# A change to a kernel

A Trainium2 kernel in raw Bass. Each change is traced through the code before it is run; then its result is given, and at the end why.

## The inputs

From the reference program:

~~~python
kernel_name = 'mk_lm_tower_d1_tok_ids1024_r4_afb59c'
~~~

The reference program's inputs, by name, type and shape:

~~~text
x: int32 [8, 512]
L0_tok_embeddings: float32 [8000, 256]
L0_attn_Wk: float32 [256, 256]
L0_attn_bk: float32 [256]
L0_attn_Wq: float32 [256, 256]
L0_attn_bq: float32 [256]
L0_attn_Wv: float32 [256, 256]
L0_attn_bv: float32 [256]
L0_attn_Wbeta: float32 [16, 256]
L0_attn_bbeta: float32 [16]
L0_attn_conv_k: float32 [256, 4]
L0_attn_conv_q: float32 [256, 4]
L0_attn_conv_v: float32 [256, 4]
L0_attn_rms_w: float32 [16]
L0_attn_Wout: float32 [256, 256]
L0_attn_bout: float32 [256]
L0_ffn_router_DE: float32 [256, 8]
L0_ffn_w_in_shared_FD: float32 [512, 256]
L0_ffn_w_out_shared_DF: float32 [256, 512]
L0_ffn_w_swiglu_FD: float32 [512, 256]
L0_ffn_w_in_eDF: float32 [8, 256, 512]
L0_ffn_w_swiglu_eDF: float32 [8, 256, 512]
L0_ffn_w_out_eFD: float32 [8, 512, 256]
~~~

## The kernel

This version passes the check below. Parts that the changes do not touch are left out, as marked.

~~~python
from contextlib import ExitStack
import numpy as np
import concourse.bass as bass
from concourse import mybir
P = 128
B, L, D = 8, 512, 256
H, DH = 16, 16
C = 32
TILES = L // P
NT = B * TILES
CH = P // C
KH = D // P
# ... lines 13 to 16 left out
HP = H // 2
NC_BATCH = L // C
GROUP = P // C
HQ = H // 4
TOP = 2
SLOTS = TOP * B * L // P + E - 1
ROW = 2 * C
WIDE = D + 4
# ... lines 25 to 37 left out
    def wait(self, n=None):
        self.eng.wait_ge(self.sem, self.base + (self.n if n is None else n) + 1)
def consts():
# ... lines 41 to 43 left out
    def add(name, a):
# ... lines 45 to 49 left out
    add("ident", np.eye(P))
    add("before", p[:, None] < p[None, :])
    add("ones", np.ones((P, P)))
    add("slot", np.broadcast_to(np.arange(SLOTS) * P, (P, SLOTS)))
    add("zeros_nt", np.zeros((P, NT)))
    add("experts", np.broadcast_to(np.arange(E), (P, E)))
    add("token", (GROUP * (np.arange(NT)[None, :] // NC_BATCH) + p[:, None] // C) * L
        + (np.arange(NT)[None, :] % NC_BATCH) * C + p[:, None] % C)
    add("no_token", NT * P + (4 * p[:, None] + np.arange(4)[None, :]) % P)
    where["kept"] = (0, at)
    add("parity", np.stack([(p // DH) % 2 == k for k in range(2)], 1))
# ... lines 61 to 65 left out
    add("average", np.stack([m, m], 2))
    n = np.arange(TILES)[None, :] * P + p[:, None] + 1.0
    add("tri_before", tri(n - 1))
    add("q_scale", np.where(p[:, None] % C < DH, 1.0, -1.0 / tri(np.arange(L) + 1.0)[None, :]))
    add("own_head", (p[:, None] // C) == (np.arange(4 * DH)[None, :] // DH))
    add("rms_eps", np.full((P, 1), 1e-6))
    add("ln_eps", np.full((P, 1), 1e-5))
    add("keep_y", np.where(p[:, None] % C < DH, 1.0, 0.0))
# ... lines 74 to 76 left out
    for u in range(2):
        for m in range(KH):
            fwd[:, u, m, :] = row[None, :] == (H * u + (m * P + p[:, None]) // DH)
            for t in range(TILES):
                back[:, t, u, m, :] = p[:, None] == (32 * t + H * u + (m * P + p[None, :]) // DH)
    add("to_heads", fwd)
    add("to_channels", back)
    where["all"] = (0, at)
    return np.concatenate(parts, 1).astype(np.float32), where
# ... lines 86 to 98 stand in the diff
    xn_dram = nc.dram_tensor("ffn_input_dram", [NT, P, D], F32, kind="Internal").ap()
    with ExitStack() as top:
        def sb(ctx, name, shape, dt=F32):
            return ctx.enter_context(nc.sbuf_tensor(name, shape, dt))
        def ps(ctx, name, shape):
            return ctx.enter_context(nc.psum_tensor(name, shape, F32))
        def sem(ctx, name):
            return ctx.enter_context(nc.semaphore(name))
        h = sb(top, "h", [P, NT, D])
# ... lines 108 to 117 left out
        tail = ExitStack()
        nx = [sb(tail, f"nx{i}", [P, C, 2, C]) for i in range(2)]
        xt = [sb(tail, f"xt{i}", [P, C, 2, C]) for i in range(2)]
        prod = sb(tail, "prod", [P, C // 2 * 2 * C // 2])
        s_nx = tail.enter_context(nc.semaphore("gram_loaded"))
        s_unit = tail.enter_context(nc.semaphore("unit_ready"))
        s_sub = tail.enter_context(nc.semaphore("vector_chain_inverse"))
        s_inv = tail.enter_context(nc.semaphore("inverse_ready"))
        s_xst = tail.enter_context(nc.semaphore("inverse_stored"))
        HALVES = 2 * (C - 1)
        EARLY = 44
        def half_step(dve, b, x):
            i, m, w = x // 2, C - 1 - x // 2, x // 2 + 1
            pr = prod[:, 0:m * 2 * w].rearrange("p (k e j) -> p k e j", e=2, j=w)
            kept = xt[b % 2][:, 0:m, :, m:C]
# ... lines 133 to 139 left out
            if x % 2 == 0:
                ins = dve.tensor_tensor(pr, nx[b % 2][:, m, :, 0:m].rearrange("p e k -> p k e").unsqueeze(3).to_broadcast([P, m, 2, w]),
                                        xt[b % 2][:, m, :, m:C].unsqueeze(1).to_broadcast([P, m, 2, w]), ALU.mult)
            else:
                ins = dve.tensor_tensor(kept, kept, pr, ALU.add)
            if x < HALVES - 1:
                ins.then_inc(s_sub, 1)
            else:
# ... lines 148 to 158 stand in the diff
        xbd = sb(tail, "xbd", [P, CH, H, C])
        sbd = sb(tail, "sbd", [P, CH, H, C])
# ... lines 161 to 178 stand in the diff
        def tok(c):
            return slice(c * C, (c + 1) * C)
        def load_x(sp, r):
            b, t = r // TILES, r % TILES
            if r:
# ... lines 184 to 193 stand in the diff
            b, t = r // TILES, r % TILES
            if r:
                sp.wait_ge(T["scored"], r)
            for c in range(CH):
                sp.dma_start(sbd[tok(c), c].rearrange("p h i -> p (h i)"), sT_dram[b, t * P + c * C:t * P + (c + 1) * C]
# ... lines 199 to 237 stand in the diff
            if r:
                pe.wait_ge(T["syz_ready"], r)
                pe.wait_ge(T["sy_ready"], r)
                if alone:
                    pe.wait_ge(T["inner_ready"], r)
            for n in range(HQ):
                for f in range(4):
                    ins = pe.matmul(bank[C * f:C * f + C, n * P:(n + 1) * P], bv_i[r % 2][:, 4 * n + f, :], xbd[:, :, 4 * n + f, :],
                                    start=True, stop=True)
            ins.then_inc(T["solved"], 1)
        def turn_yz(pe, r, bank, alone):
            pe.wait_ge(T["yz_ch_ready"], r + 1)
            if alone:
                pe.wait_ge(T["y_ready"], r + 1)
            if r:
                pe.wait_ge(T["inner_ready"], r)
            for n in range(HQ):
                ins = pe.transpose(bank[:, n * P:(n + 1) * P], yz_ch[:, n, :], ident)
            ins.then_inc(T["yz_turned"], 1)
        def apply_scores(pe, r, bank, alone):
            pe.wait_ge(T["yz_ready"], r + 1)
            pe.wait_ge(T["y_ready"], r + 1)
            if alone:
                pe.wait_ge(T["z_ready"], r + 1)
            pe.wait_ge(s_s_in, 16 * CH * (r + 1))
            for n in range(HQ):
                for f in range(4):
                    ins = pe.matmul(bank[C * f:C * f + C, n * P:(n + 1) * P], yz_tok[:, 4 * n + f, :], sbd[:, :, 4 * n + f, :],
                                    start=True, stop=True)
            ins.then_inc(T["scored"], 1)
        def turn_syz(pe, r, bank, alone):
# ... lines 269 to 272 left out
            for n in range(HQ):
                ins = pe.transpose(bank[:, n * P:(n + 1) * P], syz_ch[:, n, :], ident)
            ins.then_inc(T["syz_turned"], 1)
        def solved_out(act, r, bank):
            act.wait_ge(T["solved"], r + 1)
            if r:
# ... lines 279 to 286 stand in the diff
            if r:
                act.wait_ge(T["scored"], r)
            act.copy(yz_tok[:].rearrange("p h x -> p (h x)"), bank[:]).then_inc(T["yz_ready"], 1)
            if r >= 2:
                act.wait_ge(s_zo_st[r % 2], 16 * (r // 2))
            act.copy(zo_out[r % 2][:, 0], bank[:].rearrange("p (h w d) -> p h w d", w=2, d=DH)[:, :, 1, :]).then_inc(T["z_ready"], 1)
        def scored_out(act, r, bank):
# ... lines 294 to 296 left out
            act.copy(syz_ch[:].rearrange("p n l -> p (n l)"), bank[:]).then_inc(T["syz_ready"], 1)
            if r >= 2:
                act.wait_ge(T["q_ready"], r - 1)
            act.activation(sy_out[r % 2][:].rearrange("p c n i -> p n c i"), bank[:].rearrange("p (n c i) -> p n c i", n=HQ, c=CH),
                           ACT.Copy, scale=table("keep_y")).then_inc(T["sy_ready"], 1)
        def inner_out(act, r, bank):
            act.wait_ge(T["syz_turned"], r + 1)
            act.copy(zo_out[r % 2][:, 1], bank[:].rearrange("p (h w d) -> p h w d", w=2, d=DH)[:, :, 1, :]).then_inc(T["inner_ready"], 1)
        with ExitStack() as ctx:
            RING = 3
            h_in = sb(ctx, "h_in", [P, RING, TILES, D])
            ids_sb = sb(ctx, "ids_sb", [P, NT], I32)
            wqkv_sb = sb(ctx, "wqkv_sb", [P, KH, 3, D])
            wbeta_sb = sb(ctx, "wbeta_sb", [P, KH, H])
# ... lines 311 to 313 left out
            bbeta_sb = sb(ctx, "bbeta_sb", [P, H])
            xhat = sb(ctx, "xhat", [P, TILES, D])
# ... lines 316 to 319 left out
            xT = sb(ctx, "xT", [P, KH, L])
            raw = sb(ctx, "raw", [P, 3, KH, L + TAPS - 1])
            cv = sb(ctx, "cv", [P, 3, KH, L])
            norm = sb(ctx, "norm", [P, P])
            rnorm = norm
            th = sb(ctx, "th", [P, TILES, H])
            kT = sb(ctx, "kT", [P, KH, L])
            qT = sb(ctx, "qT", [P, KH, L])
            kqM = sb(ctx, "kqM", [P, KH, 2, 2, L])
            sq = kqM[:, :, 1].rearrange("p m n l -> p n m l")
            lin = sb(ctx, "lin", [P, TILES, H])
            eta = sb(ctx, "eta", [P, TILES, H])
            neta = sb(ctx, "neta", [P, TILES, H])
            spare = h[:].rearrange("p n d -> p (n d)").rearrange("p (k x) -> p k x", k=4)
            kk = spare[:, 0].rearrange("p (t h w d) -> p t h w d", t=TILES, w=2, d=DH)
            v_tok = sb(ctx, "v_tok", [P, TILES, D])
            bv = spare[:, 1].rearrange("p (t h w d) -> p t h w d", t=TILES, w=2, d=DH)
            ng = spare[:, 2].rearrange("p (t g x) -> p t g x", t=TILES, x=ROW)
            sT = spare[:, 3].rearrange("p (t g x) -> p t g x", t=TILES, x=ROW)
            zero = xt[1][:].rearrange("p k e i -> p (k e i)")[:, 0:4 * WIDE].rearrange("p (g d) -> p g d", g=4)
            p_i = [ps(ctx, f"p_item{i}", [P, L]) for i in range(2)]
            p_p = [ps(ctx, f"p_p{i}", [P, L]) for i in range(2)]
            p_g = ps(ctx, "p_g", [P, 4, 2, 2, 2 * ROW])
# ... lines 343 to 387 left out
            with nc.Block() as block:
                @block.sync
                def _(sp):
# ... lines 391 to 395 left out
                    sp.dma_start(out[NT], zero[:, 0, 0:D]).then_inc(s_slots, 16)
                    with sp.Fori(0, (SLOTS + 1) // 4) as n:
                        sp.dma_start(xs_dram[bass.ds(n * (4 * P), 4 * P), :].rearrange("(p g) d -> p g d", g=4),
                                     zero).then_inc(s_slots, 16)
# ... lines 400 to 423 stand in the diff
                                sp.dma_start(n_dram[b, :, t * P:(t + 1) * P, :].rearrange("g p x -> p g x"),
                                             ng[:, t]).then_inc(s_ngst, 16)
                            if half == 0:
                                sp.wait_ge(s_bv, b * 4 + 4)
# ... lines 428 to 443 stand in the diff
                    pool.memset(zero, 0.0).then_inc(s_zero0, 1)
                    pool.wait_ge(s_ids, 16)
                    def embed(b):
# ... lines 447 to 461 left out
                    pool.tensor_copy(zero[:, :, D:D + 1].bitcast(I32),
                                     table("no_token").unsqueeze(2)).then_inc(s_zero0, 1)
                    def unit(b):
# ... lines 465 to 471 stand in the diff
                        for e in range(2):
                            ins = pool.memset(flat[:, e * C:e * C + (C - 1) * (ROW + 1) + 1:ROW + 1], 1.0)
                        ins.then_inc(s_unit, 1)
                    for big in (xbd, sbd):
                        pool.memset(big[:], 0.0).then_inc(T["zeroed"], 1)
                    for b in range(B):
                        if RING <= b + 2 < B:
                            embed(b + 2)
                        if b >= AHEAD:
                            for k in range(TILES):
                                sum_queries(pool, TILES * (b - AHEAD) + k)
                        unit(b)
                @block.tensor
                def _(pe):
# ... lines 486 to 494 left out
                    def beta(b):
# ... lines 496 to 498 left out
                        for t in range(TILES):
                            for k in range(KH):
                                ins = pe.matmul(p_n[0][:, t * H:(t + 1) * H], xT[:, k, t * P:(t + 1) * P],
# ... lines 502 to 544 left out
                    def gram(b, half):
# ... lines 546 to 552 left out
                        for t in range(2 * half, 2 * half + 2):
                            for c in range(CH):
                                tok = slice(t * P + c * C, t * P + (c + 1) * C)
                                for g in range(HP):
                                    r = slice(32 * (g % 4), 32 * (g % 4) + 32)
                                    ins = pe.matmul(p_g[c * C:(c + 1) * C, g % 4, t % 2, g // 4, :], kT[r, g // 4, tok],
                                                    kqM[r, g // 4, :, :, tok].rearrange("p w e i -> p (w e) i"), start=True, stop=True)
                        ins.then_inc(s_gram, 1)
                    def item(b, k, step, bank):
                        if b >= AHEAD:
                            step(pe, TILES * (b - AHEAD) + k, p_i[bank], False)
# ... lines 564 to 599 left out
                def _(act):
# ... lines 601 to 604 left out
                    def item(b, k, step, bank):
                        if b >= AHEAD:
                            step(act, TILES * (b - AHEAD) + k, p_i[bank])
# ... lines 608 to 610 left out
                    for b in range(B):
# ... lines 612 to 664 left out
                        for k in range(KH):
                            for e in range(2):
                                act.activation(kqM[:, k, 1, e, :], qT[:, k, :], ACT.Copy,
                                               scale=table("parity")[:, e:e + 1]).then_inc(s_qm, 1)
                        if b:
                            act.wait_ge(s_st, b * STORES)
                        for u in range(2):
                            act.wait_ge(s_ktr, b * 2 + u + 1)
                            act.copy(kk[:, 2 * u:2 * u + 2, :, 0, :].rearrange("p t h d -> p (t h) d"),
                                     p_p[u][:].rearrange("p (x d) -> p x d", d=DH)).then_inc(s_kt, 1)
                            for t in range(2 * u, 2 * u + 2):
                                act.activation(kk[:, t, :, 1, :], p_p[u][:, (t % 2) * D:(t % 2 + 1) * D].rearrange("p (h d) -> p h d", d=DH),
# ... lines 677 to 683 left out
                def _(dve):
# ... lines 685 to 714 left out
                    def tap(b, n, j):
# ... lines 716 to 721 left out
                        ins = dve.scalar_tensor_tensor(cv[:, p, m, :], raw[:, p, m, j:j + L], conv_sb[:, p, m, j:j + 1],
                                                       cv[:, p, m, :], ALU.mult, ALU.add)
# ... lines 724 to 727 left out
                    def beta_times(b, what, u):
                        t = slice(2 * u, 2 * u + 2)
                        dve.wait_ge((s_kt, s_vt)[what], b * 2 + u + 1)
                        src = (kk[:, t, :, 0, :], v_tok[:, t, :].rearrange("p t (h d) -> p t h d", d=DH))[what]
                        dve.tensor_tensor(bv[:, t, :, what, :].rearrange("p t h d -> p (t h) d"),
                                          src.rearrange("p t h d -> p (t h) d"),
                                          (neta, eta)[what][:, t, :].rearrange("p t h -> p (t h)").unsqueeze(2).to_broadcast([P, 2 * H, DH]),
# ... lines 735 to 739 left out
                    for b in range(B):
                        for n in range(6):
# ... lines 742 to 744 left out
                            if n == 1:
                                dve.wait_ge(s_bps, b + 1)
                                dve.tensor_tensor(lin[:], p_n[0][:, 0:TILES * H].rearrange("p (t h) -> p t h", t=TILES),
                                                  bbeta_sb[:].unsqueeze(1).to_broadcast([P, TILES, H]), ALU.add).then_inc(s_lin, 1)
# ... lines 749 to 751 left out
                        link.did(dve.tensor_scalar(norm[:], norm[:], 1e-6, None, ALU.add))
# ... lines 753 to 755 left out
                        dve.tensor_scalar(eta[:], th[:], 0.5, 0.5, ALU.mult, ALU.add).then_inc(s_etas, 1)
                        dve.tensor_scalar(neta[:], th[:], -0.5, -0.5, ALU.mult, ALU.add).then_inc(s_etas, 1)
                        solve(b - 1, 0, 4)
                        dve.wait_ge(s_etas, 2 * b + 2)
                        if b:
                            dve.wait_ge(s_st, b * STORES)
# ... lines 762 to 764 left out
                        for n in range(4):
                            dst = (kT, qT)[n // KH]
# ... lines 767 to 780 left out
                        for half in range(2):
                            dve.wait_ge(s_gram, b * 2 + half + 1)
                            for t in range(2 * half, 2 * half + 2):
                                x = 22 + 18 * half + 2 * (t % 2)
                                dve.tensor_tensor(ng[:, t].rearrange("p (n g) (e j) -> p n g e j", g=4, e=2),
                                                  p_g[:, :, t % 2, :, 0:ROW].rearrange("p g n (e j) -> p n g e j", e=2),
# ... lines 787 to 789 left out
                                dve.tensor_tensor(sT[:, t].rearrange("p (n g) x -> p n g x", g=4),
                                                  p_g[:, :, t % 2, :, ROW:].rearrange("p g n x -> p n g x"),
                                                  table("average")[:, t * ROW:(t + 1) * ROW].unsqueeze(1).unsqueeze(1).to_broadcast(
                                                      [P, 2, 4, ROW]), ALU.mult).then_inc(s_sT, 1)
# ... lines 794 to 798 left out
        with ExitStack() as ctx:
            def pair_of(name, shape):
                return [sb(ctx, f"{name}{q}", shape) for q in range(2)]
            wout_in = sb(ctx, "wout_in", [P, KH, D])
            wout_sb = sb(ctx, "wout_sb", [P, KH, D])
            router_sb = sb(ctx, "router_sb", [P, KH, E])
            rms_sb = sb(ctx, "rms_sb", [P, 1])
# ... lines 806 to 813 stand in the diff
            osq = pair_of("osq", [P, D])
            o_sum = pair_of("o_sum", [P, H])
            o_rms = pair_of("o_rms", [P, H])
            o_scale = pair_of("o_scale", [P, H])
            o_n = pair_of("o_n", [P, D])
            oT = pair_of("oT", [P, KH, P])
            stats = pair_of("stats_b", [P, 6])
            mv = pair_of("mv_b", [P, 2])
            rstd = pair_of("rstd_b", [P, 1])
            std = pair_of("std_b", [P, 1])
            xn = pair_of("xn", [P, D])
            xnT = pair_of("xnT", [P, KH, P])
            score = pair_of("score", [P, E])
            best = pair_of("best", [P, 8])
            best_at = [a[:].bitcast(U32) for a in pair_of("best_at", [P, 8])]
            best_f = pair_of("best_f", [P, TOP])
            p_w = ps(ctx, "p_w", [P, GROUP, 2 * D])
            p_ux = ps(ctx, "p_u_turn_x", [P, 2, D])
            p_u, p_xn = p_ux[:, 0], p_ux[:, 1].rearrange("p (k l) -> p k l", k=KH)
            p_o = ps(ctx, "p_o", [P, D])
            p_x = ps(ctx, "p_turn", [P, KH, P])
            p_xf = p_x[:].rearrange("p k l -> p (k l)")
            p_i = ps(ctx, "p_item", [P, L])
# ... lines 837 to 845 stand in the diff
                "scored", "score_copied", "chain")}
            step_of = {IN_A + k: k for k in range(4)}
            step_of |= {IN_A + 4 + k: 5 + k for k in range(4)}
            step_of |= {IN_A + 8 + k: 12 + k for k in range(4)}
            item_in = {s: r for r, s in step_of.items()}
            BREAK = IN_A + 7
            def chunk(s):
                return s % NC_BATCH
            def states(s):
                return s // NC_BATCH * (NC_BATCH - 1) + min(chunk(s) + 1, NC_BATCH - 1)
            def k_loads(s):
                return sum(1 for e in range(s % 2, s + 1, 2) if chunk(e) < NC_BATCH - 1)
            def q_loads(s):
                return sum(1 for e in range(s % 2, s + 1, 2) if chunk(e))
            def lane(n):
                return slice(n * C, (n + 1) * C)
            with nc.Block() as block:
                @block.sync
                def _(sp):
                    for dst, src in ((wout_in[:], wout), (router_sb[:], router), (rms_sb[:], rms), (bout_sb[:], bout),
                                     (ids_sb[:], ids_lane)):
                        sp.dma_start(dst, src).then_inc(s_weights, 16)
                    def load_step(s):
# ... lines 869 to 908 stand in the diff
                    def gather(n):
                        pool.indirect_dma_start(h[:, n, :], None, emb, bass.IndirectOffsetOnAxis(ids_sb[:, n:n + 1].bitcast(U32), 0),
                                                bounds_check=VOCAB - 1, oob_is_err=False).then_inc(s_lane[n % 4], 16)
                    def add_bias(n):
                        pool.wait_ge(s_lane[n % 4], 16 * (n // 4 + 1))
                        pool.tensor_tensor(h[:, n, :], h[:, n, :], bout_sb[:], ALU.add).then_inc(s_hb, 1)
# ... lines 915 to 927 left out
                def _(pe):
                    def take_z(s):
                        pe.wait_ge(s_zo[s % 2], 16 * (s // 2 + 1))
# ... lines 931 to 933 left out
                            pe.wait_ge(S["xnT_ready"], s - 2)
                        ins = pe.matmul(p_u, ident, zo[s % 2][:, 0], start=True, stop=(chunk(s) == 0), skip_group_check=True)
                        if chunk(s) == 0:
                            ins.then_inc(S["u_summed"], 1)
# ... lines 938 to 948 stand in the diff
                        if s:
                            pe.wait_ge(S["o_ready"], s)
                        pe.wait_ge(s_zo[s % 2], 16 * (s // 2 + 1))
                        ins = pe.matmul(p_o[:], ident, zo[s % 2][:, 1], start=True, stop=(chunk(s) == 0), skip_group_check=True)
                        if chunk(s) == 0:
                            ins.then_inc(S["o_summed"], 1)
# ... lines 955 to 964 stand in the diff
                        if chunk(s) == NC_BATCH - 1:
                            return
                        pe.wait_ge(S["u_ready"], s + 1)
                        pe.wait_ge(s_kk[s % 2], 16 * k_loads(s))
                        if s:
                            pe.wait_ge(S["state_ready"], 2 * states(s - 1))
                        for n in range(HQ):
                            for b in range(GROUP):
                                ins = pe.matmul(p_w[:, b, n * 4 * DH:(n + 1) * 4 * DH], kk[s % 2][lane(b), n, :],
                                                u[s % 2][lane(b), n * 4 * DH:(n + 1) * 4 * DH],
# ... lines 975 to 1034 left out
                def _(act):
                    def u_out(s):
# ... lines 1037 to 1039 left out
                        act.copy(u[s % 2][:], p_u).then_inc(S["u_ready"], 1)
# ... lines 1041 to 1045 left out
                    def square(s):
                        act.wait_ge(S["o_summed"], s + 1)
                        if s >= 2:
                            act.wait_ge(S["o_ready"], s - 1)
                        act.activation(osq[s % 2][:], p_o[:], ACT.Square).then_inc(S["o_squared"], 1)
                    def head_sqrt(s):
# ... lines 1052 to 1055 left out
                        act.activation(o_rms[i][:], o_sum[i][:], ACT.Sqrt, bias=table("rms_eps"), scale=1.0 / DH
# ... lines 1057 to 1063 left out
                    def store_xn(s):
                        act.wait_ge(S["xn_ready"], s + 1)
                        act.dma_start(xn_dram[s], xn[s % 2][:]).then_inc(s_xn_out[s % 2], 16)
                    def xnT_out(s):
                        act.wait_ge(S["xn_turned"], s + 1)
                        if s >= 2:
                            act.wait_ge(s_xnT_out[s % 2], 16 * (s // 2))
                            act.wait_ge(S["scored"], s - 1)
                        act.copy(xnT[s % 2][:], p_xn).then_inc(S["xnT_ready"], 1)
                    def store_xnT(s):
                        act.wait_ge(S["xnT_ready"], s + 1)
                        act.dma_start(xnT_dram[s // TILES, :, :, s % TILES * P:(s % TILES + 1) * P], xnT[s % 2][:]
                                      ).then_inc(s_xnT_out[s % 2], 16)
# ... lines 1077 to 1103 left out
                    for i in range(2):
                        act.wait_ge(s_xn_out[i], 16 * (NT // 2))
                        act.wait_ge(s_xnT_out[i], 16 * (NT // 2))
                @block.vector
                def _(dve):
# ... lines 1109 to 1112 left out
                    def state_out(s):
                        if chunk(s) == NC_BATCH - 1:
                            return
                        dve.wait_ge(S["w_summed"], states(s))
                        for n in range(0, GROUP, 2):
                            dve.tensor_tensor(state[(s + 1) % 2][:, n:n + 2].rearrange("p b n x -> p b (n x)").rearrange(
                                                  "p b (n x) -> p b n x", n=HQ),
                                              p_w[:, n:n + 2, 0:D].rearrange("p b (n x) -> p b n x", n=HQ),
                                              table("own_head").unsqueeze(1).unsqueeze(1).to_broadcast([P, 2, HQ, 4 * DH]),
                                              ALU.mult).then_inc(S["state_ready"], 1)
                    def head_sum(s):
# ... lines 1124 to 1127 left out
                        dve.tensor_reduce(o_sum[i][:], osq[i][:].rearrange("p (h d) -> p h d", d=DH), AX, ALU.add
                                          ).then_inc(S["o_sum_ready"], 1)
                    def head_norm(s):
# ... lines 1131 to 1136 left out
                        dve.tensor_tensor(o_n[i][:].rearrange("p (h d) -> p h d", d=DH), p_o[:].rearrange("p (h d) -> p h d", d=DH),
                                          o_scale[i][:].unsqueeze(2).to_broadcast([P, H, DH]), ALU.mult).then_inc(S["o_ready"], 1)
                    def residual(s):
# ... lines 1140 to 1142 left out
                        dve.tensor_tensor(h[:, s, :], p_xf, h[:, s, :], ALU.add).then_inc(S["h_ready"], 1)
# ... lines 1144 to 1149 left out
                    def norm(s):
# ... lines 1151 to 1154 left out
                        if s >= 2:
                            dve.wait_ge(s_xn_out[i], 16 * (s // 2))
# ... lines 1157 to 1201 left out
        tail.close()
        early.close()
        with ExitStack() as ctx:
# ... lines 1205 to 1209 left out
            wo = sb(ctx, "wo", [P, E + 1, FK, D])
            xnT = [sb(ctx, f"xnT_c{i}", [P, KH, L]) for i in range(2)]
            x_rows = [sb(ctx, f"x_rows{i}", [P, 2, D]) for i in range(3)]
            rows = [sb(ctx, f"rows{i}", [P, TOP, WIDE]) for i in range(ROWS)]
            silu = [sb(ctx, f"silu{i}", [P, F]) for i in range(2)]
            hid_all = sb(ctx, "hid_all", [P, FK, L])
# ... lines 1216 to 1218 left out
            y_sb = [sb(ctx, f"y_sb{i}", [P, D]) for i in range(2)]
# ... lines 1220 to 1236 left out
            p_y = [ps(ctx, f"p_y{i}", [P, 2, D]) for i in range(2)]
# ... lines 1238 to 1246 left out
            S = {n: sem(ctx, "c_" + n) for n in (
                "counted", "summed", "chain", "routed", "gates_ready", "ids_set", "rows_ready", "mid_summed", "sw_summed",
                "silu_ready", "hid_ready", "y_summed", "y_out", "x_turned", "xT_ready", "hid_turned", "hidT_ready")}
# ... lines 1250 to 1252 left out
            with nc.Block() as block:
                @block.sync
                def _(sp):
# ... lines 1256 to 1287 left out
                    sp.wait_ge(s_out, 16 * GROUP * B)
                    sp.wait_ge(s_acc, 16 * SLOTS)
                @block.tensor
                def _(pe):
# ... lines 1292 to 1314 left out
                    def shared_down(b):
                        if b:
                            pe.wait_ge(S["y_out"], 2 * b)
# ... lines 1318 to 1352 left out
                    def down(s, e):
                        pe.wait_ge(S["hidT_ready"], s + 1)
                        pe.wait_ge(S["y_out"], 2 * B + s - 1)
# ... lines 1356 to 1385 left out
                def _(act):
# ... lines 1387 to 1393 left out
                    def scale_rows(t):
# ... lines 1395 to 1398 left out
                        for k in range(TOP):
                            act.activation(rows[q][:, k, 0:D], x_rows[j % 3][:, t % 2, :], ACT.Copy,
# ... lines 1401 to 1407 left out
                    def start_out(b):
                        act.wait_ge(S["y_out"], 2 * (b + 1))
                        per = NC_BATCH // TILES
                        for lane in range(GROUP):
                            act.dma_start(out_rows[b // per * GROUP + lane, b % per * TILES:(b % per + 1) * TILES].rearrange("c i d -> i c d"),
                                          h[lane * C:(lane + 1) * C, b * TILES:(b + 1) * TILES, :]).then_inc(s_out, 16)
# ... lines 1414 to 1430 left out
                def _(dve):
                    p_c = p_h[:].rearrange("p f t -> p (f t)").rearrange("p (n x) -> p n x", n=2)
                    link = Chain(dve, S["chain"], -1)
                    dve.tensor_tensor(count[:], picks[:, :, 0, :], picks[:, :, 1, :], ALU.add).then_inc(S["counted"], 1)
# ... lines 1435 to 1437 left out
                    for e in range(E):
                        link.did(dve.tensor_tensor_scan(upto[:, e, :], total[:, :, e], table("zeros_nt"), 0.0, ALU.add, ALU.add))
                    link.wait()
                    link.did(dve.tensor_scalar(padded_i[:], upto[:, :, NT - 1], float(P - 1), None, ALU.add))
# ... lines 1442 to 1446 left out
                    link.did(dve.tensor_tensor_scan(end[:], padded[:], table("zeros_nt")[:, 0:E], 0.0, ALU.add, ALU.add))
# ... lines 1448 to 1451 left out
                    link.did(dve.tensor_tensor(place[:], place[:], base[:].unsqueeze(1).to_broadcast([P, NT, E]), ALU.add))
                    link.wait()
                    link.did(dve.tensor_tensor(place[:].rearrange("p t e -> p (t e)"), p_c[:, 0, :],
                                               place[:].rearrange("p t e -> p (t e)"), ALU.add))
# ... lines 1456 to 1459 left out
                    link.did(dve.tensor_reduce(slot_f[:], chosen[:], AX, ALU.add))
# ... lines 1461 to 1465 left out
                    link.did(dve.tensor_reduce(past_n[:], past[:], AX, ALU.add))
# ... lines 1467 to 1474 left out
                    def add_shared(b):
                        for i in range(2):
                            dve.wait_ge(S["y_summed"], 2 * b + i + 1)
                            tiles = h[:, b * TILES + 2 * i:b * TILES + 2 * i + 2, :]
                            dve.tensor_tensor(tiles, p_y[i][:], tiles, ALU.add).then_inc(S["y_out"], 1)
                    def y_copy(s):
# ... lines 1481 to 1483 left out
                        dve.tensor_copy(y_sb[s % 2][:], p_y[s % 2][:, 0, :]).then_inc(S["y_out"], 1)
# ... lines 1485 to 1498 left out
                def _(pool):
                    pool.wait_ge(S["routed"], 1)
                    for t in range(NT):
# ... lines 1502 to 1504 left out
                        pool.tensor_copy(rows[q][:, :, D:WIDE].bitcast(I32),
                                         table("token")[:, t:t + 1].unsqueeze(1).to_broadcast([P, TOP, WIDE - D])).then_inc(S["ids_set"], 1)
# ... lines 1507 to 1511 left out
                    pool.wait_ge(s_out, 16 * GROUP * B)
                    token_rows = out.rearrange("t p d -> (t p) d")
                    for s in range(SLOTS):
                        pool.wait_ge(s_x[s % X_IN], 16 * (s // X_IN + 1))
                        pool.wait_ge(S["y_out"], 2 * B + s + 1)
                        if s:
                            pool.wait_ge(s_acc, 16 * s)
                        pool.indirect_dma_start(token_rows, bass.IndirectOffsetOnAxis(x_in[s % X_IN][:, D:D + 1].bitcast(U32), 0),
                                                y_sb[s % 2][:], None, compute_op=ALU.add).then_inc(s_acc, 16)
# ... lines 1521 to 1523 left out
def kernel(**inputs):
# ... lines 1525 to 1530 left out
    arrays = {
        "ids": np.ascontiguousarray(x["x"].reshape(NT, P).T),
        "ids_lane": np.ascontiguousarray(
            x["x"].reshape(B // GROUP, GROUP, NC_BATCH, C).transpose(1, 3, 0, 2).reshape(P, NT)),
# ... lines 1535 to 1557 left out
~~~

## The check

Each version is built for the chip and then run in the instruction-level simulator with its race detector on. The run must end, and the outputs must be finite and agree with the reference within bounds. A version can fail by a data race, a semaphore race, a deadlock, NaN or inf, wrong values, a read of memory that it has not written, or a refusal by the build. The simulator fills memory that was never written with NaN and refuses most reads of bytes that still belong to an earlier tile.

## Change 1, to the kernel above

~~~diff
--- before.py
+++ after.py
@@ -86,13 +86,12 @@
 def build(nc, ids, ids_lane, emb, wqkv, wbeta, wout, router, conv_w, qkv_b, bbeta, bout, rms, const, w_in, w_sw, w_out, out,
           where):
     n_dram = nc.dram_tensor("chunk_gram_dram", [B, HP, L, ROW], F32, kind="Internal").ap()
-    x_dram = nc.dram_tensor("chunk_inverse_dram", [B, L, H * C], F32, kind="Internal").ap()
+    x_dram = nc.dram_tensor("chunk_inverse_dram", [B, HP, NC_BATCH, C, ROW], F32, kind="Internal").ap()
     bv_dram = nc.dram_tensor("beta_kv_dram", [B, L, 2 * D], F32, kind="Internal").ap()
     sT_dram = nc.dram_tensor("scores_dram", [B, L, H * C], F32, kind="Internal").ap()
-    qT_dram = nc.dram_tensor("q_channels_dram", [B, TILES, P, HQ, P], F32, kind="Internal").ap()
-    kk_dram = nc.dram_tensor("k_tokens_dram", [NC_BATCH, B, C, 2 * D], F32, kind="Internal").ap()
-    y_dram = nc.dram_tensor("y_channels_dram", [B // GROUP, NC_BATCH, P, GROUP, HQ * C], F32, kind="Internal").ap()
-    qy_dram = nc.dram_tensor("queries_dram", [B // GROUP, NC_BATCH, P, GROUP, HQ * C], F32, kind="Internal").ap()
+    qT_dram = nc.dram_tensor("q_channels_dram", [B, HQ, P, L], F32, kind="Internal").ap()
+    kk_dram = nc.dram_tensor("k_tokens_dram", [B, L, 2 * D], F32, kind="Internal").ap()
+    yq_dram = nc.dram_tensor("y_and_queries_dram", [B // GROUP, NC_BATCH, P, GROUP, 2 * HQ * C], F32, kind="Internal").ap()
     zo_dram = nc.dram_tensor("z_and_inner_dram", [B, L, 2 * D], F32, kind="Internal").ap()
     xs_dram = nc.dram_tensor("slots_in_dram", [(SLOTS + 1) * P, WIDE], F32, kind="Internal").ap()
     xnT_dram = nc.dram_tensor("ffn_input_channels_dram", [B, P, KH, L], F32, kind="Internal").ap()
@@ -148,11 +147,9 @@
                 ins.then_inc(s_inv, 1)
         def store_inverse(sp, b):
             sp.wait_ge(s_inv, b + 1)
-            for g in range(HP):
-                sp.dma_start(x_dram[b, :, g * ROW:(g + 1) * ROW].rearrange("(c k) x -> c k x", k=C),
-                             xt[b % 2][g * NC_BATCH:(g + 1) * NC_BATCH].rearrange("p k e i -> p k (e i)")
-                             ).then_inc(s_xst, 16)
-        STORES = 16 * (16 + CH + 2)
+            sp.dma_start(x_dram[b].rearrange("g c k x -> (g c) (k x)"),
+                         xt[b % 2][:].rearrange("p k e i -> p (k e i)")).then_inc(s_xst, 16)
+        STORES = 16 * (8 + 1 + 2)
         AHEAD = 3
         ITEMS = B * TILES
         IN_A = TILES * (B - AHEAD)
@@ -161,18 +158,17 @@
         bv_i = [sb(tail, f"bv_i{i}", [P, H, 2 * DH]) for i in range(2)]
         q_i = sb(tail, "q_i", [P, HQ, P])
         yz_ch = sb(tail, "yz_ch", [P, HQ, P])
-        y_out = [sb(tail, f"y_out{i}", [P, CH, HQ, C]) for i in range(2)]
+        yq_out = [sb(tail, f"yq_out{i}", [P, CH, 2, HQ, C]) for i in range(2)]
         yz_tok = sb(tail, "yz_tok", [P, H, 2 * DH])
         zo_out = [sb(tail, f"zo_out{i}", [P, 2, H, DH]) for i in range(2)]
         syz_ch = sb(tail, "syz_ch", [P, HQ, P])
         sy_out = [sb(tail, f"sy_out{i}", [P, CH, HQ, C]) for i in range(2)]
-        qy_out = [sb(tail, f"qy_out{i}", [P, CH, HQ, C]) for i in range(2)]
         s_st = tail.enter_context(nc.semaphore("kv_stored"))
         s_x_in = tail.enter_context(nc.semaphore("item_x_loaded"))
         s_q_in = tail.enter_context(nc.semaphore("item_q_loaded"))
         s_s_in = tail.enter_context(nc.semaphore("item_scores_loaded"))
-        s_bv_in, s_y_st, s_zo_st, s_qy_st = ([tail.enter_context(nc.semaphore(f"{n}{i}")) for i in range(2)]
-                                                     for n in ("item_bv_loaded", "y_stored", "zo_stored", "queries_stored"))
+        s_bv_in, s_zo_st, s_yq_st = ([tail.enter_context(nc.semaphore(f"{n}{i}")) for i in range(2)]
+                                                     for n in ("item_bv_loaded", "zo_stored", "y_queries_stored"))
         T = {n: tail.enter_context(nc.semaphore("item_" + n)) for n in (
             "zeroed", "solved", "yz_ch_ready", "y_ready", "yz_turned", "yz_ready", "z_ready", "scored", "syz_ready", "sy_ready", "syz_turned",
             "inner_ready", "q_scaled", "q_ready")}
@@ -184,10 +180,10 @@
                 sp.wait_ge(T["solved"], r)
             else:
                 sp.wait_ge(T["zeroed"], 2)
-            sp.wait_ge(s_xst, 16 * HP * (b + 1))
+            sp.wait_ge(s_xst, 16 * (b + 1))
             sp.wait_ge(s_st, STORES * (b + 1))
             for c in range(CH):
-                sp.dma_start(xbd[tok(c), c].rearrange("p h i -> p (h i)"), x_dram[b, t * P + c * C:t * P + (c + 1) * C]
+                sp.dma_start(xbd[tok(c), c].rearrange("p h i -> p (h i)"), x_dram[b, :, t * CH + c].rearrange("g k x -> k g x")
                              ).then_inc(s_x_in, 16)
             sp.dma_start(bv_i[r % 2][:].rearrange("p h x -> p (h x)"), bv_dram[b, t * P:(t + 1) * P]).then_inc(s_bv_in[r % 2], 16)
         def load_scores(sp, r):
@@ -199,39 +195,27 @@
                              ).then_inc(s_s_in, 16)
             if r:
                 sp.wait_ge(T["q_scaled"], r)
-            sp.dma_start(q_i[:], qT_dram[b, t]).then_inc(s_q_in, 16)
-        def store_y(sp, r):
-            b, t, i = r // TILES, r % TILES, r % 2
-            sp.wait_ge(T["y_ready"], r + 1)
-            sp.dma_start(y_dram[b // GROUP, t * CH:(t + 1) * CH, :, b % GROUP].rearrange("c p x -> p c x"),
-                         y_out[i][:].rearrange("p c n i -> p c (n i)")).then_inc(s_y_st[i], 16)
-        def store_rest(sp, r):
+            sp.dma_start(q_i[:], qT_dram[b, :, :, t * P:(t + 1) * P].rearrange("n p l -> p n l")).then_inc(s_q_in, 16)
+        def store_item(sp, r):
             b, t, i = r // TILES, r % TILES, r % 2
             sp.wait_ge(T["z_ready"], r + 1)
             sp.wait_ge(T["inner_ready"], r + 1)
             sp.dma_start(zo_dram[b, t * P:(t + 1) * P], zo_out[i][:].rearrange("p w h d -> p (w h d)")).then_inc(s_zo_st[i], 16)
+            sp.wait_ge(T["y_ready"], r + 1)
             sp.wait_ge(T["q_ready"], r + 1)
-            sp.dma_start(qy_dram[b // GROUP, t * CH:(t + 1) * CH, :, b % GROUP].rearrange("c p x -> p c x"),
-                         qy_out[i][:].rearrange("p c n i -> p c (n i)")).then_inc(s_qy_st[i], 16)
-        def move_item(sp, r, more=True):
-            if more:
-                load_x(sp, r + 1)
-            store_y(sp, r)
-            if r:
-                store_rest(sp, r - 1)
-            if more:
-                load_scores(sp, r + 1)
+            sp.dma_start(yq_dram[b // GROUP, t * CH:(t + 1) * CH, :, b % GROUP].rearrange("c p x -> p c x"),
+                         yq_out[i][:].rearrange("p c w n i -> p c (w n i)")).then_inc(s_yq_st[i], 16)
         def sum_queries(pool, r):
             t, i = r % TILES, r % 2
             pool.wait_ge(s_q_in, 16 * (r + 1))
             if r >= 2:
-                pool.wait_ge(s_qy_st[i], 16 * (r // 2))
-            pool.tensor_tensor(qy_out[i][:].rearrange("p c n i -> p n c i"), q_i[:].rearrange("p n (c i) -> p n c i", c=CH),
+                pool.wait_ge(s_yq_st[i], 16 * (r // 2))
+            pool.tensor_tensor(yq_out[i][:, :, 1].rearrange("p c n i -> p n c i"), q_i[:].rearrange("p n (c i) -> p n c i", c=CH),
                                table("q_scale")[:, t * P:(t + 1) * P].rearrange("p (c i) -> p c i", c=CH).unsqueeze(1).to_broadcast(
                                    [P, HQ, CH, C]), ALU.mult).then_inc(T["q_scaled"], 1)
             pool.wait_ge(T["q_scaled"], r + 1)
             pool.wait_ge(T["sy_ready"], r + 1)
-            pool.tensor_tensor(qy_out[i][:], qy_out[i][:], sy_out[i][:], ALU.add).then_inc(T["q_ready"], 1)
+            pool.tensor_tensor(yq_out[i][:, :, 1], yq_out[i][:, :, 1], sy_out[i][:], ALU.add).then_inc(T["q_ready"], 1)
         def apply_inverse(pe, r, bank, alone):
             pe.wait_ge(s_x_in, 16 * CH * (r + 1))
             pe.wait_ge(s_bv_in[r % 2], 16 * (r // 2 + 1))
@@ -279,8 +263,8 @@
                 act.wait_ge(T["yz_turned"], r)
             act.copy(yz_ch[:].rearrange("p n l -> p (n l)"), bank[:]).then_inc(T["yz_ch_ready"], 1)
             if r >= 2:
-                act.wait_ge(s_y_st[r % 2], 16 * (r // 2))
-            act.activation(y_out[r % 2][:].rearrange("p c n i -> p n c i"), bank[:].rearrange("p (n c i) -> p n c i", n=HQ, c=CH),
+                act.wait_ge(s_yq_st[r % 2], 16 * (r // 2))
+            act.activation(yq_out[r % 2][:, :, 0].rearrange("p c n i -> p n c i"), bank[:].rearrange("p (n c i) -> p n c i", n=HQ, c=CH),
                            ACT.Copy, scale=table("keep_y")).then_inc(T["y_ready"], 1)
         def turned_out(act, r, bank):
             act.wait_ge(T["yz_turned"], r + 1)
@@ -400,24 +384,25 @@
                     for b in range(B):
                         r = TILES * (b - AHEAD)
                         if b >= AHEAD:
-                            move_item(sp, r)
-                            move_item(sp, r + 1)
+                            load_scores(sp, r + 1)
+                            load_x(sp, r + 2)
+                            store_item(sp, r)
+                            load_scores(sp, r + 2)
                         if b >= 2:
                             store_inverse(sp, b - 2)
                         if b >= AHEAD:
-                            move_item(sp, r + 2)
+                            load_x(sp, r + 3)
+                            store_item(sp, r + 1)
+                            load_scores(sp, r + 3)
                         sp.wait_ge(s_nrm, b * 4 + 4)
-                        for f in range(4):
-                            for m in range(2):
-                                for w in range(2):
-                                    sp.dma_start(qT_dram[b, :, f * C + w * DH:f * C + (w + 1) * DH, m::2].rearrange("t d n l -> d n t l"),
-                                                 qT[m * 4 * DH + f * DH:m * 4 * DH + (f + 1) * DH].rearrange("d n (t l) -> d n t l", t=TILES)
-                                                 ).then_inc(s_st, 16)
+                        for n in range(HQ):
+                            for w in range(2):
+                                sp.dma_start(qT_dram[b, n].rearrange("(f w d) l -> w f d l", w=2, d=DH)[w],
+                                             qT[n % 2 * 4 * DH:(n % 2 + 1) * 4 * DH, n // 2]).then_inc(s_st, 16)
                         sp.wait_ge(s_kt, b * 2 + 2)
                         sp.wait_ge(s_ktri, b * TILES + TILES)
-                        for c in range(CH):
-                            sp.dma_start(kk_dram[:, b].rearrange("(t c) i x -> c i t x", c=CH)[c],
-                                         kk[tok(c)].rearrange("p t h w d -> p t (h w d)")).then_inc(s_st, 16)
+                        sp.dma_start(kk_dram[b].rearrange("(t p) x -> p t x", p=P),
+                                     kk[:].rearrange("p t h w d -> p t (h w d)")).then_inc(s_st, 16)
                         for half in range(2):
                             sp.wait_ge(s_ng, b * TILES + 2 * half + 2)
                             for t in range(2 * half, 2 * half + 2):
@@ -428,16 +413,23 @@
                                 sp.dma_start(bv_dram[b].rearrange("(t p) x -> p t x", p=P),
                                              bv[:].rearrange("p t h w d -> p t (h w d)")).then_inc(s_st, 16)
                                 if b >= AHEAD:
-                                    move_item(sp, r + 3)
+                                    load_x(sp, r + 4)
+                                    store_item(sp, r + 2)
+                                    load_scores(sp, r + 4)
+                        if AHEAD <= b + 1 < B and b >= AHEAD:
+                            load_x(sp, r + 5)
                         sp.wait_ge(s_ngst, 64 * (b + 1))
                         sp.dma_start(nx[b % 2][:].rearrange("p i g j -> p (i g j)"),
                                      n_dram[b].rearrange("g (c i) x -> (g c) (i x)", i=C)).then_inc(s_nx, 16)
                         sp.wait_ge(s_sT, b * TILES + TILES)
                         sp.dma_start(sT_dram[b].rearrange("(t p) x -> p t x", p=P),
                                      sT[:].rearrange("p t g x -> p t (g x)")).then_inc(s_st, 16)
+                        if AHEAD <= b < B - 1:
+                            store_item(sp, r + 3)
                         if b == AHEAD - 1:
                             load_x(sp, 0)
                             load_scores(sp, 0)
+                            load_x(sp, 1)
                     sp.wait_ge(s_st, STORES * B)
                 @block.gpsimd
                 def _(pool):
@@ -465,7 +457,7 @@
                         if b == 1:
                             pool.wait_ge(s_slots, 16 * ((SLOTS + 1) // 4 + 1))
                         if b >= 2:
-                            pool.wait_ge(s_xst, 16 * HP * (b - 1))
+                            pool.wait_ge(s_xst, 16 * (b - 1))
                         flat = xt[b % 2][:].rearrange("p k e i -> p (k e i)")
                         pool.memset(flat, 0.0).then_inc(s_blank, 1)
                         pool.wait_ge(s_blank, b + 1)
@@ -806,8 +798,7 @@
             bout_sb = sb(ctx, "bout_sb", [P, D])
             ids_sb = sb(ctx, "ids_lane_sb", [P, NT], I32)
             kk = pair_of("kk_b", [P, HQ, 4 * 2 * DH])
-            yy = pair_of("yy", [P, GROUP, HQ, C])
-            qq = pair_of("qq", [P, GROUP, HQ, C])
+            yq = pair_of("yq", [P, GROUP, 2, HQ, C])
             zo = pair_of("zo", [P, 2, D])
             u = pair_of("u", [P, D])
             state = pair_of("state", [P, GROUP, HQ, 4 * DH])
@@ -837,9 +828,9 @@
             s_weights, s_wout = sem(ctx, "b_weights"), sem(ctx, "b_wout_scaled")
             s_hz, s_hb = sem(ctx, "b_lane_rows_zeroed"), sem(ctx, "b_lane_rows_ready")
             s_lane = [sem(ctx, f"b_embedded_lanes{i}") for i in range(4)]
-            s_yy, s_qq, s_zo, s_kk, s_xn_out, s_xnT_out = (
+            s_yq, s_zo, s_kk, s_xn_out, s_xnT_out = (
                 [sem(ctx, f"b_{n}{i}") for i in range(2)]
-                for n in ("y_loaded", "q_loaded", "zo_loaded", "kk_loaded", "xn_stored", "xnT_stored"))
+                for n in ("yq_loaded", "zo_loaded", "kk_loaded", "xn_stored", "xnT_stored"))
             S = {n: sem(ctx, "b_" + n) for n in (
                 "u_summed", "u_ready", "w_summed", "state_ready", "o_summed",
                 "o_squared", "o_sum_ready", "o_rms_ready", "var_ready", "std_ready", "o_ready", "o_turned", "oT_ready", "out_projected", "h_ready", "xn_ready", "xn_turned", "xnT_ready",
@@ -869,40 +860,40 @@
                         g, b, c, i = s // NC_BATCH, s // NC_BATCH * GROUP, chunk(s), s % 2
                         t = c // CH
                         done = (TILES * (b + GROUP - 1) + t) // 2 + 1
+                        if c % CH == 0:
+                            sp.wait_ge(s_zo_st[t % 2], 16 * done)
+                            sp.wait_ge(s_yq_st[t % 2], 16 * done)
                         if s >= 2:
                             sp.wait_ge(S["u_summed"], s - 1)
-                        if c % CH == 0:
-                            sp.wait_ge(s_y_st[t % 2], 16 * done)
-                            sp.wait_ge(s_zo_st[t % 2], 16 * done)
-                            sp.wait_ge(s_qy_st[t % 2], 16 * done)
+                            sp.wait_ge(S["o_summed"], s - 1)
                         if c:
-                            sp.dma_start(yy[i][:].rearrange("p b n i -> p (b n i)"), y_dram[g, c].rearrange("p b x -> p (b x)")
-                                         ).then_inc(s_yy[i], 16)
-                        if s >= 2:
-                            sp.wait_ge(S["o_summed"], s - 1)
+                            sp.dma_start(yq[i][:].rearrange("p b w n i -> p (b w n i)"), yq_dram[g, c].rearrange("p b x -> p (b x)")
+                                         ).then_inc(s_yq[i], 16)
                         sp.dma_start(zo[i][:].rearrange("p w d -> p (w d)"), zo_dram[b:b + GROUP, c * C:(c + 1) * C]
                                      ).then_inc(s_zo[i], 16)
                         if chunk(s) < NC_BATCH - 1:
                             if s >= 2:
                                 sp.wait_ge(S["w_summed"], states(s - 2))
                             sp.dma_start(kk[i][:].rearrange("p n x -> p (n x)"),
-                                         kk_dram[c, b:b + GROUP].rearrange("b i x -> (b i) x")).then_inc(s_kk[i], 16)
-                        if c:
-                            sp.dma_start(qq[i][:].rearrange("p b n i -> p (b n i)"), qy_dram[g, c].rearrange("p b x -> p (b x)")
-                                         ).then_inc(s_qq[i], 16)
+                                         kk_dram[b:b + GROUP, c * C:(c + 1) * C]).then_inc(s_kk[i], 16)
                     for s in range(NT):
                         load_step(s)
                         if s == 3:
                             store_inverse(sp, B - 2)
                         if s - 1 in item_in:
                             r = item_in[s - 1]
-                            move_item(sp, r, more=r + 1 < ITEMS and r != BREAK)
+                            more = r + 1 < ITEMS and r != BREAK
+                            if more:
+                                load_x(sp, r + 1)
+                            store_item(sp, r - 1)
+                            if more:
+                                load_scores(sp, r + 1)
                         if s == 11:
                             store_inverse(sp, B - 1)
                             load_x(sp, BREAK + 1)
                             load_scores(sp, BREAK + 1)
                         if s == step_of[ITEMS - 1] + 2:
-                            store_rest(sp, ITEMS - 1)
+                            store_item(sp, ITEMS - 1)
                 @block.gpsimd
                 def _(pool):
                     pool.wait_ge(s_weights, 16 * 5)
@@ -938,11 +929,11 @@
                     def read_y(s):
                         if chunk(s) == 0:
                             return
-                        pe.wait_ge(s_yy[s % 2], 16 * q_loads(s))
+                        pe.wait_ge(s_yq[s % 2], 16 * q_loads(s))
                         pe.wait_ge(S["state_ready"], 2 * states(s - 1))
                         for n in range(HQ):
                             for b in range(GROUP):
-                                ins = pe.matmul(p_u[lane(b), n * 4 * DH:(n + 1) * 4 * DH], yy[s % 2][:, b, n, :],
+                                ins = pe.matmul(p_u[lane(b), n * 4 * DH:(n + 1) * 4 * DH], yq[s % 2][:, b, 0, n, :],
                                                 state[s % 2][:, b, n, :], start=False, stop=True, skip_group_check=True)
                         ins.then_inc(S["u_summed"], 1)
                     def take_o(s):
@@ -955,10 +946,10 @@
                     def read_q(s):
                         if chunk(s) == 0:
                             return
-                        pe.wait_ge(s_qq[s % 2], 16 * q_loads(s))
+                        pe.wait_ge(s_yq[s % 2], 16 * q_loads(s))
                         for n in range(HQ):
                             for b in range(GROUP):
-                                ins = pe.matmul(p_o[lane(b), n * 4 * DH:(n + 1) * 4 * DH], qq[s % 2][:, b, n, :],
+                                ins = pe.matmul(p_o[lane(b), n * 4 * DH:(n + 1) * 4 * DH], yq[s % 2][:, b, 1, n, :],
                                                 state[s % 2][:, b, n, :], start=False, stop=True, skip_group_check=True)
                         ins.then_inc(S["o_summed"], 1)
                     def grow(s):
~~~

### Trace

1. Hunks in order.
- DRAM: `x_dram`, `qT_dram`, `kk_dram` get new shapes; `y_dram` and `qy_dram` merge into `yq_dram`.
- `store_inverse`: one DMA on `s_xst` instead of HP; `STORES` = 16·11.
- `yq_out[i]` replaces `y_out` and `qy_out`; `s_yq_st` replaces `s_y_st` and `s_qy_st`.
- `load_x`: wait `s_xst >= 16*(b+1)`, new source pattern.
- `load_scores`: new `qT_dram` pattern; `store_item` replaces `store_y`, `store_rest`, `move_item`; `sum_queries` writes `yq_out[i][:, :, 1]`.
- `solved_out` waits on `s_yq_st`, writes `yq_out[..][:, :, 0]`.
- First block, sync queue: new order of item loads and stores; 8 `qT` stores, 1 `kk` store; `load_x(sp, 1)` added at b = 2.
- `unit`: wait `s_xst >= 16*(b-1)`.
- Second block: `yq` pair, `s_yq`, `load_step` waits moved, new item order; `read_y`, `read_q` read `yq`.

2. Counts on `s_st` per batch: 8 (`qT`, HQ·2) + 1 (`kk`) + `bv` + `sT` = 11 DMAs, equal to `8 + 1 + 2`. `s_xst` gains 16 per batch, and both waits are scaled by that.

3. First block schedule. AHEAD = 3, IN_A = 4·5 = 20, BREAK = 27, r = 4(b−3).
- b = 2, end: x0, s0, x1.
- b = 3 (r = 0): s1, x2, store0, s2, inverse 1, x3, store1, s3, then x4, store2, s4, x5, `nx`, `sT`, store3.
- b = 6 (r = 12): ends with x16, store14, s16, x17, store15.
- b = 7 (r = 16): s17, x18, store16, s18, inverse 5, x19, store17, s19, x20, store18, s20. x21 is skipped since b+1 = 8; store19 is skipped since b = B−1.

Each of x0..x20, s0..s20 and store0..store18 is issued once.

4. Can x(r+4) block on its own queue? At b = 3, x4 is batch 1 and needs `s_xst >= 32` and `s_st >= 2·STORES`. Inverse 1 is issued earlier in that trip; batch 1's stores were issued at b = 1. At b = 7, x20 is batch 5, and inverse 5 precedes it.
x1 at b = 2 waits `solved >= 1`, which the tensor engine gives in its b = 3 items. What the sync queue owes batch 2 in this trip (`nx`, `sT`) precedes x1, so nothing is held behind it that trip 2 needs.

5. Does x(r+5), placed before the `nx` load, close a cycle? It waits `T["solved"] >= r+5`, the solve of the next batch's first item. That solve needs x(r+4), already issued, and with `alone` False it waits `syz_ready` and `sy_ready >= r+4`, the scores of item r+3, loaded earlier. Whether tensor reaches it without `nx` of batch b or store(r+3) depends on where `item` is called (lines 564 to 599, 612 to 664, 677 to 683), which are left out. `half_step` is spread into the next batch by `solve(b - 1, 0, 4)`, after the taps, and the wait `s_st >= b*STORES` on scalar and vector sits later in their trips. The printed lines show no cycle.

6. Does the merged semaphore close a cycle? `solved_out(r)` now waits `s_yq_st[r % 2] >= 16*(r//2)`, that is store(r−2), which needs `z_ready`, `inner_ready`, `y_ready`, `q_ready >= r−1`. Sync order has x(r+2) before store(r): x(r+2) waits `solved >= r+2`, the solve of item r+1, which needs scalar's `scored_out(r)`; that needs `q_ready >= r−1` and `solved_out(r)`, hence store(r−2), issued earlier.
Across batches, `solved_out(r+5)` needs store(r+3), at the end of trip b, which waits on item r+3's results and x(r+5). `solved_out(r+4)` needs store(r+2), issued before x(r+5). GpSimd's `sum_queries(r+3)` precedes `unit(b)` and needs store(r+1) and s(r+3), both early. The chain runs backwards in r throughout.

7. Buffer reuse. `yq_out[i][:, :, 0]` (scalar) and `[:, :, 1]` (GpSimd) are disjoint; both writers wait for store(r−2) and `store_item` waits for both `y_ready` and `q_ready`. `sy_out` is `[P, CH, HQ, C]`, the shape of `yq_out[i][:, :, 1]`. `bv_i[r % 2]` and `xbd` are rewritten after `solved >= r`. `zo_out` keeps its wait on `s_zo_st`.

8. Can two DMAs in flight meet one wait? The Trainium skill, "DMA: Bandwidth & Descriptors", warns that a shared semaphore can be filled by a later DMA. `s_x_in`: x(r+1) waits `solved >= r+1`, after tensor's wait for x(r). `s_yq_st[i]`: store(r) waits `y_ready >= r+1`, after scalar waited for store(r−2). `s_xst`: inverse b needs `s_inv >= b+1`, after `unit(b)` waited for inverse b−2; inverse b−1 may be unobserved, but `load_x` waits on the issuing queue: x4 at b = 3 waits 32 with exactly two issued. `unit(3)` waits 32 while inverse 2 is issued at b = 4; its place after s5, x6, store4 puts it behind `q_ready >= 5`, which GpSimd gives in trip 4, after `unit(3)`. In the second block inverse 6 and 7 follow a block boundary, and x24 (batch 6) waits 112 with seven issued, x28 waits 128 with eight. `s_st`: waits for `STORES*(b+1)` refer to old batches while newer stores fly, but batch b's stores follow vector's wait for `b*STORES`: the `qT` stores wait `s_nrm`, written after vector's `s_st >= b*STORES` wait, and they are first in the trip. That orders them.

9. Second block. `step_of`: items 20..23 at steps 0..3, 24..27 at 5..8, 28..31 at 12..15. At s = 1, r = 20: x21, store19, s21, which continues step 3. At s = 9, r = 27: store26 only. s = 11: x28, s28. s = 13, r = 28: x29, store27, s29. s = 16: store30; s = 17: store31. `load_step(16)` needs item 28 (`done` = 15 on slot 0), stored at s = 14. `load_step(20)` needs item 29, `load_step(28)` item 31: stored. Group 0 needs items 12..15, stored in the first block. `load_step(16)` waits 240 on slot 0 with store28 the last issued there, since store30 follows it; `load_step(20)` waits 240 on slot 1 with store31 (256) issued, but store31 followed scalar's wait for 240.

10. `yq[i]` is overwritten after `u_summed` and `o_summed >= s−1`, the two readers of step s−2. `s_yq[i]` counts loads with c ≠ 0, as `q_loads` does.

11. Layouts. `xt` partition is g·16 + c, matching `(g c)`; the load takes chunk t·CH + c as `k g x`, 32 × 512, the same order as the old row `g*ROW + x`. Old `qT_dram`: row f·32 + w·16 + d, index 2k + m, from partition m·64 + f·16 + d, plane k. New: n%2 = m, n//2 = k, the same rows. `kk_dram[b:b+4, c*C:(c+1)*C]` gives lane-major rows, with token t·128 + p; source 4 × 32 × 512 fills 128 × 512. `yq_dram` orders `(w n i)` on store and `(b w n i)` on load; `yq[:, b, w, n, :]` is 32 contiguous columns. SBUF totals are equal, since each merged pair has the size of its two parts.

12. Weighing. Counts, layouts and reuse all close on printed lines. The riskiest new access is scalar's write into `yq_out[r % 2][:, :, 0]` against store(r−2), closed by `act.wait_ge(s_yq_st[r % 2], 16 * (r // 2))`. The remaining risk is a deadlock at `load_x(sp, r + 5)`, which no printed line produces. The forecast is a pass.

Verdict before the run: it passes the check (chance of passing: 66 in 100).

### Result

The version passed the check. It also gave the right result on a Trainium2 chip.

## Why change 1 passed

A near version failed with a data race:

~~~text
RaceCondition: Single-core race (core 0)
WRITE(yq_out1) without proper synchronization with prior op READ(yq_out1) that updates y_queries_stored1 to 176, but this WRITE only waited on y_queries_stored1 >= 160. The prior op is SDMA packets on HWDGE queue of SP (qSPDynamicHW) engines 0,1,2,3,4,5,6,7,8,9,10,11,12,13,14,15 (#427 on engine 0).
Prior Instruction I-6434 :  SP DMACopy wait:S[item_q_ready]>=20 out=[dt.float32@y_and_queries_dram_set+3670016:[[1024, 128], [131072, 4], [1, 256]]] in=[dt.float32@yq_out1_set:[[1024, 128], [256, 4], [1, 256]]] queue=qSPDynamicHW mode=Copy oob_is_err=True cce_op=AluOpType.bypass single_packet=False ant_dge_precooked=True  update:S[y_queries_stored1]+=16
[cut]
~~~

From that version to this one:

~~~diff
--- before.py
+++ after.py
@@ -425,5 +425,5 @@
                         sp.dma_start(sT_dram[b].rearrange("(t p) x -> p t x", p=P),
                                      sT[:].rearrange("p t g x -> p t (g x)")).then_inc(s_st, 16)
-                        if b >= AHEAD:
+                        if AHEAD <= b < B - 1:
                             store_item(sp, r + 3)
                         if b == AHEAD - 1:
~~~

The weak point is the hand-over of item stores between the two blocks. The first block's last trip is b = 7, r = 16, so `store_item(sp, r + 3)` there is item 19. The second block already stores item 19 through `store_item(sp, r - 1)` at r = 20. The guard `if AHEAD <= b < B - 1` leaves that store to the second block alone, so each item adds one 16 to `s_yq_st[r % 2]`, which the waits `16 * (r // 2)` assume.

The near version, with `if b >= AHEAD`, stores item 19 twice. Items 1, 3, …, 19 bring `y_queries_stored1` to 160 in the first block; the repeated store (I-6434, waiting `item_q_ready >= 20`, which is item 19) takes it to 176. Item 21's write into `yq_out1` waits for 16·(21 // 2) = 160, already met, so it can overwrite bytes the DMA is still reading. The printed message does not name the writer; it is likely `solved_out` or `sum_queries`, which carry the same wait.

The count comes from the code; the Trainium skill, "DMA: Bandwidth & Descriptors", states that only a DMA's full increment marks its completion. The near version on a chip: not run.

The trace in hindsight. Steps 3 and 9 decided it: step 3 found store19 skipped at b = 7, step 9 found it issued once at s = 1, which keeps the waits of step 7 exact. Step 8's counts 32, 112 and 128 on `s_xst` recount correctly. Step 12 named the right buffer and wait but not the guard that makes the count hold. Step 5 rested on left-out lines; the result settles that `load_x(sp, r + 5)` does not deadlock. Step 8's claim that `s_nrm` follows vector's `s_st` wait also rested on left-out lines.

To carry over. When a pipelined load/store schedule is reordered across two blocks, list every item's store with real indices at the boundary and confirm each is issued exactly once; a duplicate puts the semaphore one DMA ahead, so the waits that guard buffer reuse pass early.
